# A change to a kernel

A Trainium2 kernel in raw Bass. Each change is traced through the code before it is run; then its result is given, and at the end why.

## The inputs

From the reference program:

~~~python
kernel_name = 'mk_seq_postln_d2_jaxref_r2_342a64'
~~~

The reference program's inputs, by name, type and shape:

~~~text
L0_attn_x: float32 [8, 1024, 512]
L0_attn_Wq: float32 [512, 128]
L0_attn_bq: float32 [128]
L0_attn_Wk: float32 [512, 128]
L0_attn_bk: float32 [128]
L0_attn_Wv: float32 [512, 128]
L0_attn_bv: float32 [128]
L0_attn_Wa: float32 [512, 1]
L0_attn_ba: float32 [1]
L0_attn_Wb: float32 [512, 1]
L0_attn_bb: float32 [1]
L0_attn_Wg: float32 [512, 128]
L0_attn_bg: float32 [128]
L0_attn_Wo: float32 [128, 512]
L0_attn_bo: float32 [512]
L0_ffn_qweights: int32 [6, 512, 512]
L0_ffn_scales: float32 [6, 512, 32]
L0_ffn_biases: float32 [6, 512]
L0_ffn_lora_a: float32 [6, 32, 512]
L0_ffn_lora_b: float32 [6, 512, 32]
L0_ffn_ln_gamma: float32 [3, 512]
L0_ffn_ln_beta: float32 [3, 512]
L1_attn_Wq: float32 [512, 512]
L1_attn_Wkv: float32 [512, 128]
L1_attn_Wk: float32 [128, 512]
L1_attn_Wv: float32 [128, 0]
L1_attn_Wo: float32 [512, 512]
L1_attn_q_g: float32 [32]
L1_attn_k_g: float32 [32]
L1_ffn_U1: float32 [512, 128]
L1_ffn_V1: float32 [128, 2048]
L1_ffn_b1: float32 [2048]
L1_ffn_U2: float32 [2048, 128]
L1_ffn_V2: float32 [128, 512]
L1_ffn_b2: float32 [512]
~~~

## The kernel

This version passes the check below. Parts that the changes do not touch are left out, as marked.

~~~python
import math
from contextlib import ExitStack
import concourse.bass as bass
from concourse import mybir
F32 = mybir.dt.float32
F32R = mybir.dt.float32r
I32 = mybir.dt.int32
U8 = mybir.dt.uint8
ALU = mybir.AluOpType
ACT = mybir.ActivationFunctionType
P = 128
LN_EPS = 1e-5
LO_ROW = 32
def wait(eng, sem, value):
    if isinstance(value, int) and value <= 0:
        return
    eng.wait_ge(sem, value)
def wait_apart(eng, sem, value, settled):
    if not isinstance(value, int):
        value = eng.to_reg(value)
    eng.wait_ge(*settled)
    eng.wait_ge(sem, value)
# ... lines 23 to 36 left out
class KeptInSbuf:
    def __init__(self, nc, w, shape):
        batches, _, dim = shape
# ... lines 40 to 47 left out
        at = self.small_at = self.base + self.LAYERS * layer
        self.ident4 = placed(nc, "kept_ident4", [P, 4, P], F32, at)
# ... lines 50 to 60 left out
        self.x_in = [placed(nc, f"kept_x_in{m}", tile, F32, at + m * size_of(tile)) for m in range(2)]
        self.free_at = at + 2 * size_of(tile)
def delta_rule_and_weights(nc, x, w, consts, masks, x1, q, kept):
# ... lines 64 to 66 left out
    GB = 4
    GROUPS = batches // GB
    CHUNKS = steps // P
    LEVELS = P.bit_length() - 1
    PROJ = 4 * width
    FILLED = 5 + GROUPS
# ... lines 73 to 80 left out
    with nc.cleanup_on_exit(), ExitStack() as ctx:
        at_of = {}
        def lay(at, entries, limit=None):
# ... lines 84 to 95 left out
        gate, khat, bv, DT, A, qkA, qkT, XZ, S, x_in, x_res = ([None] * GROUPS for _ in range(11))
# ... lines 97 to 99 left out
        qkT[0], XZ[0], S[0], a_first = lay(W_at[1], [
            ("qkT0", [P, GB, 3, P], F32), ("XZ0", [P, GB, 2, P], F32), ("S0", [P, GB, 2, P], F32), ("a_first", wide_tile, F32)], W_at[2])
        *W, MnT = lay(W_at[2], [(f"W{i}", wide_tile, F32) for i in range(LEVELS)] + [("MnT", wide_tile, F32)], W_at[3])
# ... lines 103 to 105 left out
        w_lo, xT_hi, xT_lo, x_res[0] = lay(W_at[4], [
            ("w_lo", [P, KT, PROJ], F32R), ("xT_hi", [P, GB, KT, P], F32R), ("xT_lo", [P, GB, KT, P], F32R), ("x_res0", [P, GB, dim], F32)], W_at[6])
        mask, wo_st, sq = lay(kept.b_all_at, [("mask", [P, LEVELS, P], I32), ("wo_st", [P, dim], F32), ("sq", [P, P], F32)], kept.x_in_at)
# ... lines 109 to 121 left out
        ident4 = kept.ident4
        ident = ident4[:, 0, :]
# ... lines 124 to 132 left out
        A_LO = slice(RANK, 2 * RANK)
        def bank(name):
            return ctx.enter_context(nc.psum_tensor(f"delta_{name}", [P, 512], F32))
        p_tr = [bank("p_tr0"), bank("p_tr1")]
        p_pj = [bank("p_pj0"), bank("p_pj1")]
        p_small = bank("p_small")
        p_wide = bank("p_wide")
        p_pair = [bank("p_pair0"), bank("p_pair1")]
        wide = p_wide[:, :].rearrange("p (s n) -> p s n", s=GB)
        small = p_small[:, :].rearrange("p (s n) -> p s n", s=GB)
        pair = [p[:, :].rearrange("p (s z n) -> p s z n", s=2, z=2) for p in p_pair]
        pair4 = [p[:, :].rearrange("p (s n) -> p s n", s=GB) for p in p_pair]
# ... lines 145 to 150 stand in the diff
        p_ab = p_tr[0][:, 0:2 * GB].rearrange("p (s z) -> p s z", z=2)
# ... lines 152 to 158 stand in the diff
        prep_names = """scale_in unit_done small_in b_all_in lb_in la_early_in la_late_in x_first lb_hi_done lb_lo_done la_hi_done la_lo_done lbT_ps lbT_done
            dequant_done rows_used wT_ps W_hi_done W_lo_done""".split()
        w_ = {n: sem(f"weights_{n}") for n in prep_names}
        q_in = [sem(f"weights_q_in{l}") for l in range(QLAYERS)]
        x_in_dma = [sem(f"x_in_dma{g}") for g in range(GROUPS)]
        x_res_dma = [sem(f"x_res_dma{g}") for g in range(GROUPS)]
        block = ctx.enter_context(nc.Block())
        def rows(dram, c, g):
            return dram[g * GB:(g + 1) * GB, bass.ds(c * P, P), :].rearrange("b p d -> p b d")
# ... lines 168 to 189 stand in the diff
        def tail(text):
            order = []
# ... lines 192 to 201 stand in the diff
            dequant.5.0 low.3.2 tile.3.3 dequant.5.1 low.3.3 tile.4.0 dequant.5.2 low.4.0 tile.4.1 dequant.5.3 low.4.1 tile.4.2 low.4.2 tile.4.3 low.4.3
            tile.5.0 low.5.0 tile.5.1 low.5.1 tile.5.2 low.5.2 tile.5.3 low.5.3 whole_banks""")
        RING = [piece[:2] for piece in TAIL if piece[0] in ("lbT", "tile")]
        def ring_bank(*piece):
            return p_tr[RING.index(piece) % 2]
        def ring_free(eng, *piece):
            n = RING.index(piece) - 2
            if n >= 0:
                what, i = RING[n]
                if what == "lbT":
                    eng.wait_ge(w_["lbT_done"], i + 1)
# ... lines 213 to 231 stand in the diff
        @block.sync
        def _(sp):
            sp.dma_start(ident4[:, :, :], consts[:, 0:GB * P].rearrange("p (s n) -> p s n", s=GB)).then_inc(s_["consts_in"], 16)
            sp.dma_start(x_in[0][:, :, :], rows(x, 0, 0)).then_inc(x_in_dma[0], 16)
            sp.wait_ge(s_["w_in"], 16 * 7)
            sp.dma_start(mask[:, :, :], masks.rearrange("p (l n) -> p l n", l=LEVELS)).then_inc(s_["mask_in"], 16)
            for g in range(1, GROUPS):
                sp.dma_start(x_in[g][:, :, :], rows(x, 0, g)).then_inc(x_in_dma[g], 16)
            for g in range(GROUPS):
                sp.dma_start(x_res[g][:, :, :], rows(x, 0, g)).then_inc(x_res_dma[g], 16)
            sp.dma_start(scale[:, :, :, :], q["scales"].rearrange("l (k p) g -> p l k g", p=P)).then_inc(w_["scale_in"], 16)
            sp.dma_start(kept.b_col[:, :, :], q["biases"].rearrange("l (k p) -> p l k", p=P), allow_slow_non_contiguous=True).then_inc(w_["small_in"], 16)
            sp.dma_start(kept.gamma[:, :, :], q["ln_gamma"].rearrange("l (k p) -> p l k", p=P), allow_slow_non_contiguous=True).then_inc(w_["small_in"], 16)
            sp.dma_start(kept.beta[:, :, :], q["ln_beta"].rearrange("l (k p) -> p l k", p=P), allow_slow_non_contiguous=True).then_inc(w_["small_in"], 16)
# ... lines 246 to 258 stand in the diff
                for i in range(3):
                    sp.dma_start(st[i * RANK:(i + 1) * RANK, :, :], q["lora_a"][layers].rearrange("l r d -> r l d")).then_inc(w_[arrived], 16)
            sp.wait_ge(s_["w_hi_done"], 2)
            sp.wait_ge(s_["w_lo_done"], 2)
            sp.wait_ge(s_["w_ab_done"], 2)
# ... lines 264 to 269 stand in the diff
            load_rows(3)
            load_la(la_st_early, slice(0, EARLY), "la_early_in")
            sp.wait_ge(s_["qkT_ps"], GB * GROUPS * CHUNKS)
            sp.wait_ge(s_["kbv_done"], 5 * GROUPS * CHUNKS)
            sp.dma_start(lb[:, :, :], q["lora_b"].rearrange("l (k p) r -> p (l k) r", p=P)).then_inc(w_["lb_in"], 16)
            store(CHUNKS - 1, 0)
            sp.wait_ge(s_["inverse_ps"], 2 * GROUPS * CHUNKS)
            for i, l in enumerate(kept.BIAS_LAYERS):
                sp.dma_start(kept.b_all[:, i, :], q["biases"][l:l + 1, :].to_broadcast([P, dim])).then_inc(w_["b_all_in"], 16)
            sp.wait_ge(s_["PT_ps"], GROUPS * CHUNKS)
            load_la(la_st_late, slice(EARLY, QLAYERS), "la_late_in")
            sp.wait_ge(w_["rows_used"], 1)
            load_rows(4)
            sp.wait_ge(s_["S_done"], GB * GROUPS * CHUNKS)
            sp.wait_ge(s_["x1_out"], 16 * GROUPS)
            for g in range(GROUPS):
                sp.dma_start(kept.x_in[g][:, :, :], rows(x1, 0, g)).then_inc(w_["x_first"], 16)
            sp.wait_ge(w_["rows_used"], 2)
            load_rows(5)
            store(CHUNKS - 1, 1)
# ... lines 290 to 292 left out
            sp.wait_ge(s_["x1_out"], 16 * GROUPS * CHUNKS)
        @block.gpsimd
        def _(pool):
            nc.gpsimd.memset(w_ab[:, :, :].bitcast(F32), 0.0).then_inc(s_["w_ab_zero"], 1)
            nc.gpsimd.memset(minus_half[:, :], -0.5).then_inc(s_["filled"], 1)
            nc.gpsimd.memset(eps[:, :], LN_EPS).then_inc(s_["filled"], 1)
            nc.gpsimd.memset(row_a[:, :], 0.0).then_inc(s_["row_zero"], 1)
            nc.gpsimd.memset(a_rest[:, :, :], 0.0).then_inc(s_["filled"], 1)
            pool.wait_ge(s_["row_zero"], 1)
            nc.gpsimd.memset(row_a[0:1, :], 1.0).then_inc(s_["filled"], 1)
            nc.gpsimd.memset(a_first[:, :, :], 0.0).then_inc(s_["filled"], 1)
# ... lines 304 to 310 stand in the diff
                n = GROUPS * c + g
# ... lines 312 to 317 stand in the diff
                pool.wait_ge(s_["rn_done"], 4 * n + 2 * h + 1)
                pool.wait_ge(s_["ab_done"], n + 1)
                nc.gpsimd.tensor_tensor(rnb[:, half], rn[:, half], ab[:, half, 1], ALU.mult).then_inc(s_["rn_done"], 1)
            def qkA_(c, g, _):
# ... lines 322 to 324 left out
                nc.gpsimd.tensor_tensor(
                    qkA[g][:, :, :, :], qkT[g][:, :, 0:2, :],
                    A[g][:, :, :].unsqueeze(2).to_broadcast([P, GB, 2, P]), ALU.mult).then_inc(s_["qkA_done"], 1)
            def stats_(c, g, s):
# ... lines 329 to 333 left out
            def residual(s):
                def piece(c, g, _):
                    if s == 0:
                        pool.wait_ge(x_res_dma[g], 16 * c + 16)
# ... lines 338 to 344 stand in the diff
                act.dma_start(w_st[:, :, j * P:(j + 1) * P], w[name].rearrange("(k p) c -> p k c", p=P)).then_inc(s_["w_in"], 16)
            for j, name in enumerate(("Wa", "Wb")):
                act.dma_start(w_st[:, :, PROJ + j:PROJ + j + 1], w[name].rearrange("(k p) c -> p k c", p=P), allow_slow_non_contiguous=True).then_inc(s_["w_in"], 16)
            act.dma_start(wo_st[:, :], w["Wo"]).then_inc(s_["w_in"], 16)
            at = 0
            for name in ("bq", "bk", "bv", "bg"):
                size = w[name].shape[0]
                act.dma_start(b_all[:, at:at + size], w[name].unsqueeze(0).to_broadcast([P, size])).then_inc(s_["b_in"], 16)
                at += size
            act.dma_start(bo_all[:, :], w["bo"].unsqueeze(0).to_broadcast([P, dim])).then_inc(s_["bo_in"], 16)
# ... lines 355 to 357 left out
            nc.scalar.activation(w_hi[:, :, :], w_st[:, :, :], ACT.Copy).then_inc(s_["w_hi_done"], 1)
            nc.scalar.activation(wo_hi[:, :], wo_st[:, :], ACT.Copy).then_inc(s_["w_hi_done"], 1)
            act.wait_ge(s_["b_in"], B_IN)
            act.wait_ge(s_["bank_written"], 2)
            def seed(c, g, s):
                n = GROUPS * c + g
                if s < 2:
                    wait(act, s_["z_done"], GB * (n - 1) - 1 + s)
# ... lines 366 to 368 left out
            def xT(c, g, s):
# ... lines 370 to 372 left out
            def square(c, g, s):
# ... lines 374 to 378 left out
            def copy_(c, g, s):
                nc.scalar.activation(qkv[:, s, :], p_pj[s % 2][:, 0:3 * P], ACT.Copy)
                nc.scalar.activation(gate[g][:, s, :], p_pj[s % 2][:, 3 * P:4 * P], ACT.Sigmoid).then_inc(s_["proj_done"], 1)
            def ab_(c, g, _):
                act.wait_ge(s_["ab_ps"], GROUPS * c + g + 1)
                nc.scalar.activation(ab_low[:, :, :], p_ab_parts[LO_ROW:, :, :], ACT.Copy).then_inc(s_["ab_low_done"], 1)
# ... lines 385 to 387 left out
            def decay(c, g, _):
                act.wait_ge(s_["abT_ps"], GROUPS * c + g + 1)
                nc.scalar.activation(ab[:, :, :], p_ab, ACT.Copy).then_inc(s_["ab_done"], 1)
            def U(c, g, _):
                act.wait_ge(s_["UT_ps"], GROUPS * c + g + 1)
                nc.scalar.activation(UT[:, :, :], pair4[1], ACT.Copy).then_inc(s_["UT_done"], 1)
            def qkT_(c, g, s):
                act.wait_ge(s_["qkT_ps"], GB * (GROUPS * c + g) + s + 1)
                nc.scalar.activation(qkT[g][:, s, :, :], p_tr[s % 2][:, 0:3 * P].rearrange("p (j n) -> p j n", j=3),
                                     ACT.Copy).then_inc(s_["qkT_done"], 1)
# ... lines 398 to 415 stand in the diff
                nc.scalar.activation(lb3[:, part, 0:2, :], lb[:, part, :].unsqueeze(2).to_broadcast([P, 2 * KT, 2, RANK]), ACT.Copy).then_inc(w_["lb_hi_done"], 1)
            def la_hi(c, g, l):
                act.wait_ge(w_["la_early_in" if l < EARLY else "la_late_in"], 48)
                nc.scalar.activation(of_layer(la_early, la_late, l), of_layer(la_st_early, la_st_late, l), ACT.Copy).then_inc(w_["la_hi_done"], 1)
            def lbT_(c, g, l):
                act.wait_ge(w_["lbT_ps"], l + 1)
                nc.scalar.activation(of_layer(lbT_early, lbT_late, l), ring_bank("lbT", l)[0:STACK, :], ACT.Copy).then_inc(w_["lbT_done"], 1)
            def tile(c, g, i):
# ... lines 424 to 430 stand in the diff
            dve.wait_ge(s_["w_hi_done"], 2)
            nc.vector.tensor_tensor(w_lo[:, :, :], w_st[:, :, 0:PROJ], as_f32(w_hi[:, :, 0:PROJ]), ALU.subtract).then_inc(s_["w_lo_done"], 1)
# ... lines 433 to 436 left out
            settled = (s_["filled"], FILLED)
            dve.wait_ge(*settled)
            def xT(c, g, s):
# ... lines 440 to 442 left out
            def ab_(c, g, _):
                dve.wait_ge(s_["ab_low_done"], GROUPS * c + g + 1)
                nc.vector.tensor_tensor(ab_sum[:, :, :], p_ab_row, ab_low[:, :, :], ALU.add).then_inc(s_["ab_sum_done"], 1)
            def root(c, g, h):
# ... lines 447 to 450 left out
            def decay(c, g, _):
# ... lines 452 to 454 left out
                nc.vector.tensor_tensor_scan(DT[g][:, :, :].rearrange("p s n -> p (s n)"), p_wide[:, :],
                                             ident4[:, :, :].rearrange("p s n -> p (s n)"), 0.0, ALU.mult, ALU.add).then_inc(s_["scan_done"], 1)
            def kh(c, g, h):
                n = GROUPS * c + g
                half = slice(2 * h, 2 * h + 2)
# ... lines 460 to 462 left out
                nc.vector.tensor_tensor(kb[:, half, :], k, rnb[:, half].unsqueeze(2).to_broadcast([P, 2, P]), ALU.mult).then_inc(s_["kbv_done"], 1)
                nc.vector.tensor_tensor(khat[g][:, half, :], k, rn[:, half].unsqueeze(2).to_broadcast([P, 2, P]), ALU.mult).then_inc(s_["kbv_done"], 1)
            def A_(c, g, _):
                n = GROUPS * c + g
                dve.wait_ge(s_["a_first_done"], n + 1)
                nc.vector.tensor_tensor_scan(A[g][:, :, :].rearrange("p s n -> p (s n)"), p_wide[:, :],
                                             a_first[:, :, :].rearrange("p s n -> p (s n)"), 0.0, ALU.mult, ALU.add).then_inc(s_["scan_done"], 1)
            def bv_(c, g, _):
                nc.vector.tensor_tensor(bv[g][:, :, :], qkv[:, :, 2 * P:3 * P], ab[:, :, 1:2].to_broadcast([P, GB, P]), ALU.mult).then_inc(s_["kbv_done"], 1)
            def MnT_(c, g, h):
# ... lines 473 to 491 stand in the diff
                dve.wait_ge(s_["KS_ps"], n + 1)
                nc.vector.tensor_tensor(bR[:, :, :], bv[g][:, :, :], wide, ALU.subtract).then_inc(s_["bR_done"], 1)
            def U(c, g, _):
                dve.wait_ge(s_["U_ps"], GROUPS * c + g + 1)
                nc.vector.tensor_tensor(wU[:, :, :], pair4[0], DT[g][:, :, P - 1:P].to_broadcast([P, GB, P]), ALU.mult).then_inc(s_["wU_done"], 1)
            def PT_(c, g, _):
                dve.wait_ge(s_["PT_ps"], GROUPS * c + g + 1)
                nc.vector.tensor_tensor(PT[:, :, :], wide, DT[g][:, :, :], ALU.mult).then_inc(s_["PT_done"], 1)
            def O(c, g, _):
# ... lines 501 to 503 left out
                for s in range(GB):
                    dve.wait_ge(s_["S_ps"], 2 * n + s // 2 + 1)
                    nc.vector.scalar_tensor_tensor(S[g][:, s, :, :], S[g][:, s, :, :], A[g][:, s, P - 1:P], pair[s // 2][:, s % 2, :, :],
                                                   ALU.mult, ALU.add).then_inc(s_["S_done"], 1)
            def ogT(c, g, _):
# ... lines 509 to 517 left out
            def stats_(c, g, s):
# ... lines 519 to 523 left out
            def norm(c, g, s):
# ... lines 525 to 533 left out
            def dequant(c, g, i):
# ... lines 535 to 537 left out
                nc.vector.scalar_tensor_tensor(tile, tile.bitcast(I32), QUANT_STEP, scale[:, l, k, :].unsqueeze(2).to_broadcast([P, QGROUPS, dim // QGROUPS]),
                                               ALU.subtract, ALU.mult).then_inc(w_["dequant_done"], 1)
            def lb_lo(c, g, _):
                dve.wait_ge(w_["lb_hi_done"], 3)
                nc.vector.tensor_tensor(lb3[:, :, 2, :], lb[:, :, :], as_f32(lb3[:, :, 0, :]), ALU.subtract).then_inc(w_["lb_lo_done"], 1)
            def la_lo(c, g, l):
                dve.wait_ge(w_["la_hi_done"], l + 1)
                la = of_layer(la_early, la_late, l)[A_LO, :]
                nc.vector.tensor_tensor(la, of_layer(la_st_early, la_st_late, l)[A_LO, :], as_f32(la), ALU.subtract).then_inc(w_["la_lo_done"], 1)
            def low(c, g, i):
# ... lines 548 to 554 stand in the diff
            pe.wait_ge(s_["consts_in"], 16)
            pe.wait_ge(s_["filled"], FILLED)
            mm = nc.tensor.matmul
            for i in range(2):
                mm(p_pj[i][:, :], ident, ident4[:, :, :].rearrange("p s n -> p (s n)"), start=True, stop=True).then_inc(s_["bank_written"], 1)
            def xT(c, g, s):
                n = GROUPS * c + g
                if s == 0:
                    pe.wait_ge(x_in_dma[g], 16 * c + 16)
                if s >= 2:
                    pe.wait_ge(s_["xT_lo_done"], GB * n + s - 1)
                for k in range(KT):
                    last = nc.tensor.transpose(tr4[s % 2][:, k, :], x_in[g][:, s, k * P:(k + 1) * P], ident)
                last.then_inc(s_["xT_ps"], 1)
            def proj(c, g, s):
                n = GROUPS * c + g
                if isinstance(n, int) and n == s == 0:
# ... lines 572 to 582 left out
            def ab_(c, g, _):
# ... lines 584 to 591 left out
            def decay(c, g, _):
                n = GROUPS * c + g
                settled = (s_["filled"], FILLED)
# ... lines 595 to 602 left out
            def qkT_(c, g, s):
# ... lines 604 to 612 left out
                for j, src in enumerate((qkv[:, s, 0:P], kb[:, s, :], khat[g][:, s, :])):
                    last = nc.tensor.transpose(p_tr[s % 2][:, j * P:(j + 1) * P], src, ident)
                last.then_inc(s_["qkT_ps"], 1)
            def kk(c, g, h):
                n = GROUPS * c + g
                pe.wait_ge(s_["qkT_done"], GB * n + 2 * h + 2)
                for s in (2 * h, 2 * h + 1):
                    last = mm(kk_halves[h][:, s % 2, :], qkT[g][:, s, 2, :], qkT[g][:, s, 1, :], start=True, stop=True)
                last.then_inc(s_["kk_ps"], 1)
            def M(c, g, h):
                n = GROUPS * c + g
                pe.wait_ge(s_["MnT_done"], 2 * n + h + 1)
                if h == 0:
                    pe.wait_ge(s_["scan_done"], 2 * n + 2)
# ... lines 627 to 664 stand in the diff
                wait(pe, s_["S_done"], GB * (n - 1))
                for s in range(GB):
                    last = mm(wide[:, s, :], qkA[g][:, s, 1, :], S[g][:, s, 1, :], start=True, stop=True)
                last.then_inc(s_["KS_ps"], 1)
            def U(c, g, _):
                n = GROUPS * c + g
                pe.wait_ge(s_["inverse_done"], 2 * n + 2)
                pe.wait_ge(s_["bR_done"], n + 1)
                for s in range(GB):
                    last = mm(pair4[1][:, s, :], bR[:, s, :], XZ[g][:, s, 1, :], start=True, stop=True)
                last.then_inc(s_["UT_ps"], 1)
                for s in range(GB):
                    last = mm(pair4[0][:, s, :], XZ[g][:, s, 1, :], bR[:, s, :], start=True, stop=True)
                last.then_inc(s_["U_ps"], 1)
            def PT_(c, g, _):
                pe.wait_ge(s_["UT_done"], GROUPS * c + g + 1)
                for s in range(GB):
                    last = mm(wide[:, s, :], UT[:, s, :], qkT[g][:, s, 0, :], start=True, stop=True)
                last.then_inc(s_["PT_ps"], 1)
            def O(c, g, _):
# ... lines 685 to 699 left out
            def ogT(c, g, _):
# ... lines 701 to 720 left out
                    last = nc.tensor.transpose(ring_bank("lbT", l)[0:STACK, k * P:(k + 1) * P], as_f32(lb3[:, KT * l + k, :, :]).rearrange("p c r -> p (c r)"), ident)
                last.then_inc(w_["lbT_ps"], 1)
            def tile(c, g, i):
# ... lines 724 to 728 left out
                for k in range(KT):
                    last = mm(out[:, k * P:(k + 1) * P], rows_of[l % 4][:, k, j * P:(j + 1) * P], ident, start=k == 0, stop=False, is_transpose=True, skip_group_check=True)
# ... lines 731 to 736 left out
                   skip_group_check=True).then_inc(w_["wT_ps"], 1)
            def whole_banks(c, g, _):
# ... lines 739 to 745 stand in the diff
    KT = dim // P
    LAYERS = kept.LAYERS
    BLOCKS = LAYERS // 2
    R = kept.R
    RT = R // P
    STREAMS = 2
    STEPS = chunk_steps // P
    assert dim == 512 and RT == KT == 4 and STREAMS * RT == batches and BLOCKS == 3
    with nc.cleanup_on_exit(), ExitStack() as ctx:
        at = [kept.free_at]
        def sb(name, shape, dt=F32):
            made = placed(nc, f"quant_{name}", shape, dt, at[0])
            at[0] += size_of(shape)
# ... lines 759 to 762 left out
        W_hi, W_lo, x_in, b_all, b_col, gamma, beta = kept.W_hi, kept.W_lo, kept.x_in, kept.b_all, kept.b_col, kept.gamma, kept.beta
        BIAS_LAYERS = kept.BIAS_LAYERS
        ident = kept.ident4[:, 0, :]
        def per_stream(name, shape, dt=F32):
            return [sb(f"{name}{m}", shape, dt) for m in range(STREAMS)]
        x_in_dma = [sem(f"x_in_dma_{m}") for m in range(STREAMS)]
        y_in_dma = [sem(f"y_in_dma_{m}") for m in range(STREAMS)]
        x3 = x3.rearrange("(b t) d -> b t d", b=batches)
        def rows(dram, t, m):
            return dram[m * RT:(m + 1) * RT, bass.ds(t * P, P), :].rearrange("b p d -> p b d")
# ... lines 773 to 777 left out
        stats = per_stream("stats", [P, RT, 6])
# ... lines 779 to 784 left out
        S = [{n: sem(f"{n}_{m}") for n in names} for m in range(STREAMS)]
        filled = sem("filled")
# ... lines 787 to 789 left out
        ORDER = []
        def put(stage, m, b, parts, behind=0):
# ... lines 792 to 822 left out
        def moved(order, piece, after):
            order = [p for p in order if p != piece]
# ... lines 825 to 832 left out
        def run(eng, stages, order):
            for what, m, b, i, behind in order:
                if not behind and what in stages:
                    stages[what](0, m, b, i)
            with eng.Fori(1, STEPS) as t:
                for what, m, b, i, behind in order:
                    if what in stages:
                        stages[what](t - behind, m, b, i)
            for what, m, b, i, behind in order:
                if behind and what in stages:
                    stages[what](STEPS - 1, m, b, i)
        PRODUCTS = [piece for piece in ORDER if piece[0] in ("up", "down", "leave")]
        assert len(PRODUCTS) % len(lin) == 0
        lin_of = {piece[:4]: lin[n % len(lin)] for n, piece in enumerate(PRODUCTS)}
        def lin_free(eng, t, *piece):
            n = [p[:4] for p in PRODUCTS].index(piece) - len(lin)
            what, m, b, i, behind = PRODUCTS[n]
            t = t + PRODUCTS[n + len(lin)][4] - behind - (n < 0)
            signal, count = {"up": ("lin_read", RT * (BLOCKS * t + b) + i + 1),
# ... lines 852 to 854 left out
        SEED_AHEAD = 2
        ORDER_ACT = []
        for n, piece in enumerate(ORDER):
            if piece in PRODUCTS:
                what, m, b, i, behind = PRODUCTS[(PRODUCTS.index(piece) + SEED_AHEAD) % len(PRODUCTS)]
# ... lines 860 to 869 left out
        def _(sp):
            def load(t, m):
                sp.wait_ge(S[m]["z_ps"], RT * t)
                sp.dma_start(x_in[m][:, :, :], rows(x1, t, m)).then_inc(x_in_dma[m], 16)
            def load_residual(t, m):
                sp.wait_ge(S[m]["yT_ps"], KT * BLOCKS * (t + 1))
                sp.dma_start(y[m][:, :, :], rows(x1, t, m)).then_inc(y_in_dma[m], 16)
            def store(t, m):
                sp.wait_ge(S[m]["x3_done"], RT * t + RT)
                sp.dma_start(rows(x3, t, m), y[m][:, :, :]).then_inc(S[m]["x_out"], 16)
# ... lines 880 to 1081 left out
def low_rank_mlp_layer(nc, x3, w, consts, out):
# ... lines 1083 to 1085 left out
    FT = HIDDEN // P
    R = 512
    RT = R // P
    STEPS = rows_total // R
    LAG = 3
    RING = LAG + 1
# ... lines 1092 to 1095 left out
    with nc.cleanup_on_exit(), ExitStack() as ctx:
# ... lines 1097 to 1100 left out
        def bank(name):
# ... lines 1102 to 1108 left out
        ident = sb("ident", [P, P])
        eps = sb("eps", [P, RT])
        minus_half = sb("minus_half", [P, RT])
        def pair(name, shape, dt=F32):
            return [sb(f"{name}{i}", shape, dt) for i in range(2)]
        x_in = pair("x_in", [P, RT, dim])
        x_res = pair("x_res", [P, RT, dim])
# ... lines 1116 to 1124 left out
        stats = sb("stats", [P, RT, 6])
# ... lines 1126 to 1135 left out
        s_ = {n: sem(n) for n in names}
        x_in_dma, x_res_dma, x_out = [[sem(f"{n}{i}") for i in range(2)] for n in ("x_in_dma", "x_res_dma", "x_out")]
        w_in = {n: sem(f"{n}_in") for n in shapes}
        FILLED = (s_["filled"], 2)
        block = ctx.enter_context(nc.Block())
        def rows(dram, u):
            return dram[bass.ds(u * R, R), :].rearrange("(r p) d -> p r d", p=P)
# ... lines 1143 to 1155 left out
        def _(sp):
# ... lines 1157 to 1164 left out
            def load(t, i):
                sp.wait_ge(s_["xT_ps"], KT * (2 * t + i - 1))
                sp.dma_start(x_in[i][:, :, :], rows(x3, 2 * t + i)).then_inc(x_in_dma[i], 16)
            def store(t, i):
                sp.wait_ge(s_["x_done"], RT * (2 * t + i + 1))
                sp.dma_start(rows(out, 2 * t + i), z[i][:, :, :]).then_inc(x_out[i], 16)
# ... lines 1171 to 1185 left out
        def _(pool):
# ... lines 1187 to 1195 left out
            def residual(t, i):
                pool.wait_ge(x_res_dma[i], 16 * t + 16)
                for r in range(RT):
                    nc.gpsimd.tensor_tensor(x_res[i][:, r, :], x_res[i][:, r, :], b2_all[:, :], ALU.add).then_inc(s_["res_done"], 1)
# ... lines 1200 to 1215 left out
        def _(act):
# ... lines 1217 to 1230 left out
            def step(t, i, first, last):
                u = 2 * t + i
                for f in range(FT):
                    if f == LAG and not first:
                        leave_q(u - 1, 1 - i)
                    n, at = FT * u + f, f % RING
# ... lines 1237 to 1256 left out
        def _(dve):
# ... lines 1258 to 1283 left out
            def step(t, i, first, last):
                u = 2 * t + i
                for f in range(FT):
                    if f == LAG and not first:
                        leave_q(u - 1, 1 - i)
                    n, at = FT * u + f, f % RING
# ... lines 1290 to 1413 left out
~~~

## The check

Each version is built for the chip and then run in the instruction-level simulator with its race detector on. The run must end, and the outputs must be finite and agree with the reference within bounds. A version can fail by a data race, a semaphore race, a deadlock, NaN or inf, wrong values, a read of memory that it has not written, or a refusal by the build. The simulator fills memory that was never written with NaN and refuses most reads of bytes that still belong to an earlier tile.

## Change 1, to the kernel above

~~~diff
--- before.py
+++ after.py
@@ -145,6 +145,14 @@
         tr4 = [p[:, :].rearrange("p (s n) -> p s n", s=GB) for p in p_tr]
         halves = [p[:, 0:2 * P].rearrange("p (s n) -> p s n", s=2) for p in (p_wide, p_tr[1])]
         kk_halves = [p[:, 0:2 * P].rearrange("p (s n) -> p s n", s=2) for p in (p_small, p_tr[0])]
+        def of_level(columns, i):
+            return columns.rearrange("p s (n z b) -> p s n z b", z=2, b=2 ** i)
+        def first(columns, i):
+            return of_level(columns, i)[:, :, :, 0, :]
+        def second(columns, i):
+            return of_level(columns, i)[:, :, :, 1, :]
+        def packed(bank, i):
+            return bank[:, :, 0:P // 2].rearrange("p s (n b) -> p s n b", b=2 ** i)
         p_ab_row = p_tr[0][0:2, :].rearrange("p (s n) -> p s n", s=GB)
         p_ab_parts = p_tr[0][0:LO_ROW + 2, :].rearrange("p (s n) -> p s n", s=GB)
         p_a0 = p_tr[1][:, 0:GB]
@@ -152,7 +160,7 @@
         names = """consts_in mask_in w_ident w_in b_in bo_in res_done w_hi_done w_lo_done w_ab_zero w_ab_done ab_low_done ab_sum_done bank_written seeded filled
             xT_ps xT_hi_done xT_lo_done ab_ps ab_row_done abT_ps row_zero proj_ps sq_done floor_done proj_done ab_done rn_done kbv_done
             qkT_ps qkT_done abc_ps a_first_done scan_done qkA_done kk_ps MnT_done M_ps W0_done
-            Y_ps W_done Z_ps Z_done X_ps X_done inverse_ps inverse_done KS_ps bR_done U_ps UT_ps wU_done UT_done PT_ps PT_done
+            x_ident Y_ps W_done Z_ps Z0_done Z1_done X_ps X_done inverse_ps inverse_done KS_ps bR_done U_ps UT_ps wU_done UT_done PT_ps PT_done
             S_ps S_done O_ps og_done ogT_ps ogT_hi_done ogT_lo_done attn_ps z_done stats_done mv_done
             veps_done rstd_done x1_done x1_out""".split()
         s_ = {n: sem(n) for n in names}
@@ -168,22 +176,32 @@
         def order(text):
             pieces = []
             for word in text.split():
-                what, i = word.rstrip("'").split(".")
-                pieces.append((what, int(i), word.endswith("'")))
+                what, *i = word.rstrip("'").split(".")
+                i = tuple(int(v) for v in i)
+                pieces.append((what, i if len(i) > 1 else i[0], word.count("'")))
             return pieces
         ORDER = order("""
-            xT.0 xT.1 KS.0' proj.0 sq.0 copy.0 U.0' xT.2 proj.1 sq.1 copy.1 PT.0' xT.3 S.0' O.0' ab.0 root.0 proj.2 sq.2 copy.2 ogT.0' decay.0 kh.0
+            bv.0' xT.0 xT.1 KS.0' proj.0 stats.0'' stats.1'' stats.2'' sq.0 copy.0 U.0' xT.2 proj.1 norm.0'' stats.3'' norm.1'' sq.1 copy.1 PT.0' xT.3 norm.2'' norm.3''
+            S.0' O.0' ab.0 root.0 proj.2 sq.2 copy.2 ogT.0' decay.0 kh.0
             proj.3 sq.3 root.1 qkT.0 qkT.1 copy.3 attn.0' A.0 kh.1 kk.0 attn.1' MnT.0 qkT.2 qkT.3 qkA.0 z.0' M.0 W0.0 attn.2' z.1' kk.1 attn.3' MnT.1 M.1 W0.1
-            Y.1 bv.0 z.2' X.1 Y.2 z.3' stats.0' X.2 Y.3 stats.1' norm.0' X.3 Y.4 stats.2' norm.1' X.4 Y.5 stats.3' norm.2' X.5 Y.6 norm.3' inverse.6""")
+            Y.1.0 T.0 Y.1.1 T.1 X.1.0 Z.1.0 X.1.1 z.2'
+            Y.2.0 Z.1.1 Y.2.1 X.2.0 Z.2.0 X.2.1 z.3'
+            Y.3.0 Z.2.1 Y.3.1 X.3.0 Z.3.0 X.3.1
+            Y.4.0 Z.3.1 Y.4.1 X.4.0 Z.4.0 X.4.1
+            Y.5.0 Z.4.1 Y.5.1 X.5.0 Z.5.0 X.5.1
+            Y.6.0 Z.5.1 Y.6.1 inverse.0 inverse.1""")
         def dequants(*tiles):
-            return [("dequant", tile, False) for tile in tiles]
-        MORE = {("KS", 0, True): [("unit", 0, False)] + dequants((0, 0), (0, 1), (0, 2)),
-                ("xT", 3, False): dequants((0, 3), (1, 0), (1, 1)),
-                ("ab", 0, False): dequants((1, 2), (1, 3), (2, 0), (2, 1), (2, 2), (2, 3))}
+            return [("dequant", tile, 0) for tile in tiles]
+        MORE = {("KS", 0, 1): [("unit", 0, 0)] + dequants((0, 0), (0, 1), (0, 2)),
+                ("xT", 3, 0): dequants((0, 3), (1, 0), (1, 1)),
+                ("ab", 0, 0): dequants((1, 2), (1, 3), (2, 0), (2, 1), (2, 2), (2, 3))}
         for i in range(EARLY):
-            MORE["X", i + 2, False] = [("la_hi", i, False)]
+            MORE["X", (i + 2, 1), 0] = [("la_hi", i, 0)]
         for i in range(3):
-            MORE["Y", i + 4, False] = [("lb_hi", i, False)]
+            MORE["Y", (i + 4, 0), 0] = [("lb_hi", i, 0)]
+        for i in range(GB):
+            MORE["X", (i + 2, 0), 0] = [("stats", i, 1)]
+            MORE["Z", (i + 2, 1), 0] = [("norm", i, 1)]
         ORDER_LAST = []
         for piece in ORDER:
             ORDER_LAST += [piece] + MORE.get(piece, [])
@@ -192,10 +210,10 @@
             for word in text.split():
                 what, *i = word.split(".")
                 i = tuple(int(v) for v in i)
-                order.append((what, i if len(i) > 1 else i[0] if i else 0, True))
+                order.append((what, i if len(i) > 1 else i[0] if i else 0, 1))
             return order
         TAIL = tail("""
-            lb_lo KS lbT.0 lbT.1 la_lo.0 la_lo.1 U tile.0.0 PT dequant.3.0 tile.0.1 low.0.0 S dequant.3.1 low.0.1 tile.0.2 O low.0.2 tile.0.3
+            bv lb_lo KS lbT.0 lbT.1 la_lo.0 la_lo.1 U tile.0.0 PT dequant.3.0 tile.0.1 low.0.0 S dequant.3.1 low.0.1 tile.0.2 O low.0.2 tile.0.3
             ogT low.0.3 lbT.2 lbT.3 attn.0 tile.1.0 attn.1 z.0 stats.0 low.1.0 tile.1.1 attn.2 z.1 stats.1 norm.0 low.1.1 tile.1.2 attn.3 z.2 stats.2 norm.1 la_lo.2
             low.1.2 tile.1.3 z.3 stats.3 norm.2 la_lo.3 low.1.3 tile.2.0 norm.3 la_hi.4 la_hi.5 dequant.3.2 low.2.0 tile.2.1 dequant.3.3 low.2.1 tile.2.2
             dequant.4.0 low.2.2 tile.2.3 dequant.4.1 low.2.3 lbT.4 lbT.5 tile.3.0 la_lo.4 dequant.4.2 low.3.0 tile.3.1 la_lo.5 dequant.4.3 low.3.1 tile.3.2
@@ -213,19 +231,17 @@
                 else:
                     eng.wait_ge(w_["W_lo_done"], KT * i[0] + i[1] + 1)
         def run(eng, pieces):
-            def preparation(c, g, prior, order=ORDER):
-                for what, i, recurrence in order:
-                    if what in pieces and not recurrence:
-                        pieces[what](c, g, i)
-                    elif what in pieces and prior is not None:
-                        pieces[what](*prior, i)
-            preparation(0, 0, None)
-            preparation(0, 1, (0, 0))
+            def preparation(*rounds, order=ORDER):
+                for what, i, behind in order:
+                    if what in pieces and behind < len(rounds):
+                        pieces[what](*rounds[behind], i)
+            preparation((0, 0))
+            preparation((0, 1), (0, 0))
             with eng.Fori(1, CHUNKS - 1) as c:
-                preparation(c, 0, (c - 1, 1))
-                preparation(c, 1, (c, 0))
-            preparation(CHUNKS - 1, 0, (CHUNKS - 2, 1))
-            preparation(CHUNKS - 1, 1, (CHUNKS - 1, 0), ORDER_LAST)
+                preparation((c, 0), (c - 1, 1), (c - 1, 0))
+                preparation((c, 1), (c, 0), (c - 1, 1))
+            preparation((CHUNKS - 1, 0), (CHUNKS - 2, 1), (CHUNKS - 2, 0))
+            preparation((CHUNKS - 1, 1), (CHUNKS - 1, 0), (CHUNKS - 2, 1), order=ORDER_LAST)
             for what, i, _ in TAIL:
                 if what in pieces:
                     pieces[what](CHUNKS - 1, 1, i)
@@ -246,13 +262,21 @@
             def store(c, g):
                 wait(sp, s_["x1_done"], GB * (GROUPS * c + g + 1))
                 sp.dma_start(rows(x1, c, g), z[:, :, :]).then_inc(s_["x1_out"], 16)
-            with sp.Fori(0, CHUNKS - 1) as c:
+            def load(c, g):
+                wait(sp, s_["xT_ps"], GB * (GROUPS * c + g - 1))
+                sp.dma_start(x_in[g][:, :, :], rows(x, c, g)).then_inc(x_in_dma[g], 16)
+            def load_residual(c, g):
+                sp.dma_start(x_res[g][:, :, :], rows(x, c, g)).then_inc(x_res_dma[g], 16)
+            with sp.Fori(0, CHUNKS - 2) as c:
                 for g in range(GROUPS):
-                    wait(sp, s_["xT_ps"], GB * (GROUPS * c + g + 1))
-                    sp.dma_start(x_in[g][:, :, :], rows(x, c + 1, g)).then_inc(x_in_dma[g], 16)
+                    load(c + 1, g)
                 for g in range(GROUPS):
                     store(c, g)
-                    sp.dma_start(x_res[g][:, :, :], rows(x, c + 1, g)).then_inc(x_res_dma[g], 16)
+                    load_residual(c + 1, g)
+            for g in range(GROUPS):
+                load(CHUNKS - 1, g)
+            store(CHUNKS - 2, 0)
+            load_residual(CHUNKS - 1, 0)
             def load_rows(l):
                 sp.dma_start(rows_of[l % 4][:, :, :].bitcast(I32), q["qweights"][l].rearrange("(k p) d -> p k d", p=P)).then_inc(q_in[l], 16)
             def load_la(st, layers, arrived):
@@ -264,6 +288,8 @@
             load_rows(0)
             sp.wait_ge(s_["xT_ps"], GB * (GROUPS * CHUNKS - 1))
             load_rows(1)
+            store(CHUNKS - 2, 1)
+            load_residual(CHUNKS - 1, 1)
             sp.wait_ge(s_["xT_ps"], GB * GROUPS * CHUNKS)
             load_rows(2)
             sp.wait_ge(s_["proj_ps"], GB * GROUPS * CHUNKS)
@@ -304,7 +330,7 @@
             for g in range(GROUPS):
                 nc.gpsimd.memset(S[g][:, :, :, :], 0.0).then_inc(s_["filled"], 1)
             pool.wait_ge(s_["consts_in"], 16)
-            for i in range(LEVELS):
+            for i in range(1, LEVELS):
                 nc.gpsimd.tensor_copy(W[i][:, :, :], ident4[:, :, :]).then_inc(s_["w_ident"], 1)
             pool.wait_ge(s_["filled"], FILLED)
             def root(c, g, h):
@@ -312,6 +338,12 @@
                 half = slice(2 * h, 2 * h + 2)
                 pool.wait_ge(s_["floor_done"], 2 * n + h + 1)
                 nc.gpsimd.tensor_tensor(rn[:, half], ss_floor[:, half], minus_half[:, half], ALU.pow).then_inc(s_["rn_done"], 1)
+            def identity(c, g, h):
+                n = GROUPS * c + g
+                if h == 0:
+                    if not isinstance(n, int) or n > 1:
+                        wait_apart(pool, s_["Y_ps"], 2 * (LEVELS - 1) * (n - 1), (s_["filled"], FILLED))
+                    nc.gpsimd.tensor_copy(XZ[g][:, :, 0, :], ident4[:, :, :]).then_inc(s_["x_ident"], 1)
             def kh(c, g, h):
                 n = GROUPS * c + g
                 half = slice(2 * h, 2 * h + 2)
@@ -338,7 +370,7 @@
                     nc.gpsimd.tensor_tensor(x_res[g][:, s, :], x_res[g][:, s, :], bo_all[:, :], ALU.add).then_inc(s_["res_done"], 1)
                 return piece
             pool.wait_ge(s_["bo_in"], 16)
-            run(pool, {"KS": residual(0), "U": residual(1), "PT": residual(2), "S": residual(3), "root": root, "kh": kh, "qkA": qkA_, "stats": stats_})
+            run(pool, {"KS": residual(0), "U": residual(1), "PT": residual(2), "S": residual(3), "xT": identity, "root": root, "kh": kh, "qkA": qkA_, "stats": stats_})
         @block.scalar
         def _(act):
             for j, name in enumerate(("Wq", "Wk", "Wv", "Wg")):
@@ -398,18 +430,23 @@
             def ogT(c, g, _):
                 act.wait_ge(s_["ogT_ps"], GROUPS * c + g + 1)
                 nc.scalar.activation(ogT_hi[:, :, :], small, ACT.Copy).then_inc(s_["ogT_hi_done"], 1)
-            def Y(c, g, i):
-                for h in range(2):
-                    act.wait_ge(s_["Z_ps"], 2 * ((LEVELS - 1) * (GROUPS * c + g) + i - 1) + h + 1)
-                    nc.scalar.activation(XZ[g][:, 2 * h:2 * h + 2, 1, :], pair[h][:, :, 1, :], ACT.Copy).then_inc(s_["Z_done"], 1)
-            def X(c, g, i):
-                for h in range(2):
-                    act.wait_ge(s_["X_ps"], 2 * ((LEVELS - 2) * (GROUPS * c + g) + i - 1) + h + 1)
-                    nc.scalar.activation(XZ[g][:, 2 * h:2 * h + 2, 0, :], pair[h][:, :, 0, :], ACT.Copy).then_inc(s_["X_done"], 1)
-            def inverse(c, g, _):
-                for h in range(2):
-                    act.wait_ge(s_["inverse_ps"], 2 * (GROUPS * c + g) + h + 1)
-                    nc.scalar.activation(XZ[g][:, 2 * h:2 * h + 2, 1, :], pair[h][:, :, 0, :], ACT.Copy).then_inc(s_["inverse_done"], 1)
+            def T(c, g, h):
+                if h == 1:
+                    act.wait_ge(s_["Z_ps"], 2 * (LEVELS - 1) * (GROUPS * c + g) + h + 1)
+                    nc.scalar.activation(XZ[g][:, 2 * h:2 * h + 2, 1, :], kk_halves[h], ACT.Copy).then_inc(s_["Z1_done"], 1)
+            def Z(c, g, at):
+                i, h = at
+                if h == 1:
+                    act.wait_ge(s_["Z_ps"], 2 * ((LEVELS - 1) * (GROUPS * c + g) + i) + h + 1)
+                    nc.scalar.activation(second(XZ[g][:, 2 * h:2 * h + 2, 1, :], i), packed(kk_halves[h], i), ACT.Copy).then_inc(s_["Z1_done"], 1)
+            def X(c, g, at):
+                i, h = at
+                act.wait_ge(s_["X_ps"], 2 * ((LEVELS - 2) * (GROUPS * c + g) + i - 1) + h + 1)
+                nc.scalar.activation(first(XZ[g][:, 2 * h:2 * h + 2, 0, :], i), packed(pair[h][:, :, 0, :], i), ACT.Copy).then_inc(s_["X_done"], 1)
+            def inverse(c, g, h):
+                act.wait_ge(s_["inverse_ps"], 2 * (GROUPS * c + g) + h + 1)
+                nc.scalar.activation(second(XZ[g][:, 2 * h:2 * h + 2, 1, :], LEVELS - 1), packed(pair[h][:, :, 0, :], LEVELS - 1),
+                                     ACT.Copy).then_inc(s_["inverse_done"], 1)
             def lb_hi(c, g, i):
                 act.wait_ge(w_["lb_in"], 16)
                 part = slice(2 * KT * i, 2 * KT * (i + 1))
@@ -424,7 +461,7 @@
                 l, j = i
                 act.wait_ge(w_["wT_ps"], KT * l + j + 1)
                 nc.scalar.activation(kept.W_hi[l][:, j, :], ring_bank("tile", i)[:, :], ACT.Copy).then_inc(w_["W_hi_done"], 1)
-            run(act, {"xT": xT, "ab": ab_, "decay": decay, "sq": square, "copy": copy_, "U": U, "qkT": qkT_, "ogT": ogT, "Y": Y, "X": X, "inverse": inverse,
+            run(act, {"xT": xT, "ab": ab_, "decay": decay, "sq": square, "copy": copy_, "U": U, "qkT": qkT_, "ogT": ogT, "T": T, "Z": Z, "X": X, "inverse": inverse,
                       "lb_hi": lb_hi, "la_hi": la_hi, "lbT": lbT_, "tile": tile})
         @block.vector
         def _(dve):
@@ -473,19 +510,31 @@
                 n = GROUPS * c + g
                 two = slice(2 * h, 2 * h + 2)
                 dve.wait_ge(s_["kk_ps"], 2 * n + h + 1)
+                if h == 0:
+                    dve.wait_ge(s_["x_ident"], n + 1)
                 dve.wait_ge(s_["scan_done"], 2 * n + 1)
                 nc.vector.scalar_tensor_tensor(MnT[:, two, :], kk_halves[h], -1.0, DT[g][:, two, :], ALU.mult, ALU.mult).then_inc(s_["MnT_done"], 1)
             def W0(c, g, h):
+                n = GROUPS * c + g
                 if isinstance(c, int) and (c, g, h) == (0, 0, 0):
-                    dve.wait_ge(s_["w_ident"], LEVELS)
+                    dve.wait_ge(s_["w_ident"], LEVELS - 1)
                     dve.wait_ge(s_["mask_in"], 16)
-                wait_apart(dve, s_["M_ps"], 2 * (GROUPS * c + g) + h + 1, settled)
-                nc.vector.copy_predicated(W[0][:, 2 * h:2 * h + 2, :], mask[:, 0:1, :].to_broadcast([P, 2, P]), halves[h]).then_inc(s_["W0_done"], 1)
-            def Y(c, g, i):
-                for h in range(2):
-                    wait_apart(dve, s_["Y_ps"], 2 * ((LEVELS - 1) * (GROUPS * c + g) + i - 1) + h + 1, settled)
-                    nc.vector.copy_predicated(W[i][:, 2 * h:2 * h + 2, :], mask[:, i:i + 1, :].to_broadcast([P, 2, P]),
-                                              halves[h]).then_inc(s_["W_done"], 1)
+                wait_apart(dve, s_["M_ps"], 2 * n + h + 1, settled)
+                nc.vector.copy_predicated(XZ[g][:, 2 * h:2 * h + 2, 0, :], mask[:, 0:1, :].to_broadcast([P, 2, P]), halves[h]).then_inc(s_["W0_done"], 1)
+            def Y(c, g, at):
+                i, h = at
+                wait_apart(dve, s_["Y_ps"], 2 * ((LEVELS - 1) * (GROUPS * c + g) + i - 1) + h + 1, settled)
+                nc.vector.copy_predicated(first(W[i][:, 2 * h:2 * h + 2, :], i), first(mask[:, i:i + 1, :], i).to_broadcast([P, 2, P // 2 >> i, 1 << i]),
+                                          packed(halves[h], i)).then_inc(s_["W_done"], 1)
+            def T(c, g, h):
+                if h == 0:
+                    dve.wait_ge(s_["Z_ps"], 2 * (LEVELS - 1) * (GROUPS * c + g) + h + 1)
+                    nc.vector.tensor_copy(XZ[g][:, 2 * h:2 * h + 2, 1, :], kk_halves[h]).then_inc(s_["Z0_done"], 1)
+            def Z(c, g, at):
+                i, h = at
+                if h == 0:
+                    dve.wait_ge(s_["Z_ps"], 2 * ((LEVELS - 1) * (GROUPS * c + g) + i) + h + 1)
+                    nc.vector.tensor_copy(second(XZ[g][:, 2 * h:2 * h + 2, 1, :], i), packed(kk_halves[h], i)).then_inc(s_["Z0_done"], 1)
             def KS(c, g, _):
                 n = GROUPS * c + g
                 dve.wait_ge(s_["kbv_done"], 5 * n + 5)
@@ -548,7 +597,7 @@
                 l, j = i
                 dve.wait_ge(w_["W_hi_done"], KT * l + j + 1)
                 nc.vector.tensor_tensor(kept.W_lo[l][:, j, :], ring_bank("tile", i)[:, :], as_f32(kept.W_hi[l][:, j, :]), ALU.subtract).then_inc(w_["W_lo_done"], 1)
-            run(dve, {"xT": xT, "ab": ab_, "root": root, "decay": decay, "kh": kh, "A": A_, "bv": bv_, "MnT": MnT_, "W0": W0, "Y": Y, "KS": KS, "U": U, "PT": PT_, "O": O,
+            run(dve, {"xT": xT, "ab": ab_, "root": root, "decay": decay, "kh": kh, "A": A_, "bv": bv_, "MnT": MnT_, "W0": W0, "Y": Y, "T": T, "Z": Z, "KS": KS, "U": U, "PT": PT_, "O": O,
                       "ogT": ogT, "z": z_, "stats": stats_, "norm": norm, "unit": unit_, "dequant": dequant, "lb_lo": lb_lo, "la_lo": la_lo, "low": low})
         @block.tensor
         def _(pe):
@@ -627,38 +676,50 @@
                 for s in (2 * h, 2 * h + 1):
                     last = nc.tensor.transpose(halves[h][:, s % 2, :], MnT[:, s, :], ident)
                 last.then_inc(s_["M_ps"], 1)
-            def Y(c, g, i):
+            def Y(c, g, at):
+                i, h = at
                 n = GROUPS * c + g
                 if i == 1:
-                    wait(pe, s_["S_done"], GB * n)
-                for h in range(2):
-                    if i == 1:
-                        pe.wait_ge(s_["W0_done"], 2 * n + h + 1)
-                    else:
-                        pe.wait_ge(s_["X_done"], 2 * ((LEVELS - 2) * n + i - 2) + h + 1)
-                    X = W[0] if i == 1 else XZ[g][:, :, 0, :]
-                    for s in (2 * h, 2 * h + 1):
-                        last = mm(halves[h][:, s % 2, :], MnT[:, s, :], X[:, s, :], start=True, stop=True)
-                    last.then_inc(s_["Y_ps"], 1)
-                    for s in (2 * h, 2 * h + 1):
-                        last = nc.tensor.transpose(pair[h][:, s % 2, 1, :], X[:, s, :], ident)
-                    last.then_inc(s_["Z_ps"], 1)
-            def X(c, g, i):
-                e = 2 * ((LEVELS - 1) * (GROUPS * c + g) + i - 1)
-                for h in range(2):
-                    pe.wait_ge(s_["Z_done"], e + h + 1)
-                    pe.wait_ge(s_["W_done"], e + h + 1)
-                    for s in (2 * h, 2 * h + 1):
-                        last = mm(pair[h][:, s % 2, 0, :], XZ[g][:, s, 1, :], W[i][:, s, :], start=True, stop=True)
-                    last.then_inc(s_["X_ps"], 1)
-            def inverse(c, g, i):
-                e = 2 * ((LEVELS - 1) * (GROUPS * c + g) + i - 1)
-                for h in range(2):
-                    pe.wait_ge(s_["Z_done"], e + h + 1)
-                    pe.wait_ge(s_["W_done"], e + h + 1)
-                    for s in (2 * h, 2 * h + 1):
-                        last = mm(pair[h][:, s % 2, 0, :], W[i][:, s, :], XZ[g][:, s, 1, :], start=True, stop=True)
-                    last.then_inc(s_["inverse_ps"], 1)
+                    if h == 0:
+                        wait(pe, s_["S_done"], GB * n)
+                    pe.wait_ge(s_["W0_done"], 2 * n + h + 1)
+                else:
+                    pe.wait_ge(s_["X_done"], 2 * ((LEVELS - 2) * n + i - 2) + h + 1)
+                two = slice(2 * h, 2 * h + 2)
+                X, out = first(XZ[g][:, two, 0, :], i), packed(halves[h], i)
+                for s in range(2):
+                    last = mm(out[:, s], MnT[:, 2 * h + s, :], X[:, s], start=True, stop=True)
+                last.then_inc(s_["Y_ps"], 1)
+            def T(c, g, h):
+                for s in range(2):
+                    last = nc.tensor.transpose(kk_halves[h][:, s, :], XZ[g][:, 2 * h + s, 0, :], ident)
+                last.then_inc(s_["Z_ps"], 1)
+            def X(c, g, at):
+                i, h = at
+                e = (LEVELS - 1) * (GROUPS * c + g) + i
+                pe.wait_ge(s_["Z1_done" if h else "Z0_done"], e)
+                pe.wait_ge(s_["W_done"], 2 * e - 1 + h)
+                two = slice(2 * h, 2 * h + 2)
+                W_first, out = first(W[i][:, two, :], i), packed(pair[h][:, :, 0, :], i)
+                for s in range(2):
+                    last = mm(out[:, s], XZ[g][:, 2 * h + s, 1, :], W_first[:, s], start=True, stop=True)
+                last.then_inc(s_["X_ps"], 1)
+            def Z(c, g, at):
+                i, h = at
+                two = slice(2 * h, 2 * h + 2)
+                Z_second, out = second(XZ[g][:, two, 1, :], i), packed(kk_halves[h], i)
+                for s in range(2):
+                    last = mm(out[:, s], W[i][:, 2 * h + s, :], Z_second[:, s], start=True, stop=True)
+                last.then_inc(s_["Z_ps"], 1)
+            def inverse(c, g, h):
+                e = (LEVELS - 1) * (GROUPS * c + g) + LEVELS - 1
+                pe.wait_ge(s_["Z1_done" if h else "Z0_done"], e)
+                pe.wait_ge(s_["W_done"], 2 * e - 1 + h)
+                two = slice(2 * h, 2 * h + 2)
+                Z_second, out = second(XZ[g][:, two, 1, :], LEVELS - 1), packed(pair[h][:, :, 0, :], LEVELS - 1)
+                for s in range(2):
+                    last = mm(out[:, s], W[LEVELS - 1][:, 2 * h + s, :], Z_second[:, s], start=True, stop=True)
+                last.then_inc(s_["inverse_ps"], 1)
             def KS(c, g, _):
                 n = GROUPS * c + g
                 pe.wait_ge(s_["qkA_done"], n + 1)
@@ -739,7 +800,7 @@
                 pe.wait_ge(s_["S_done"], GB * (GROUPS * c + g + 1))
                 for out in (p_small, p_wide, *p_pair):
                     mm(out[:, :], la_late[:, 0, 0:P], lbT_late[:, 0, :], start=True, stop=True)
-            run(pe, {"xT": xT, "ab": ab_, "proj": proj, "decay": decay, "qkT": qkT_, "kk": kk, "M": M, "Y": Y, "X": X, "inverse": inverse,
+            run(pe, {"xT": xT, "ab": ab_, "proj": proj, "decay": decay, "qkT": qkT_, "kk": kk, "M": M, "Y": Y, "T": T, "Z": Z, "X": X, "inverse": inverse,
                      "KS": KS, "U": U, "PT": PT_, "S": S_, "O": O, "ogT": ogT, "attn": attn, "lbT": lbT_, "tile": tile, "whole_banks": whole_banks})
 def quantised_mlp_steps(nc, x1, w, x3, kept):
     batches, chunk_steps, dim = x1.shape
~~~

### Trace

1. Hunks in order.
- New views `of_level`, `first`, `second` split 128 columns into half-blocks of 2^i; `packed` groups the first `P // 2` columns of a bank's slot into blocks of 2^i. `Z_done` becomes `Z0_done`/`Z1_done`, and `x_ident` is new.
- `order` now parses pairs and a count of primes (0, 1 or 2 rounds behind). `bv.0` moves to the front as `bv.0'`, and `stats`/`norm` become two rounds behind. `Y`, `X`, `Z`, `T`, `inverse` are split by half. `MORE` is re-keyed.
- `TAIL` gains a leading `bv`, and `run` passes up to three rounds.
- SP: `load`, `load_residual`, the loop is one chunk shorter, the rest is unrolled.
- Pool: W[1..6] only, and `identity` fills slot 0 of `XZ[g]`.
- ACT/DVE/PE: new `T`, `Z`, `X`, `Y`, `inverse`, on banks `p_small`, `p_tr[0]`, `p_wide`, `p_tr[1]`, `p_pair`.

2. Pool `identity`. LEVELS is 7. Does it overwrite slot 0 while an earlier round still reads it? The wait is `Y_ps >= 12 * (n - 1)`. `Y` increments 12 times a round (i = 1..6, h = 0, 1), so this covers every round up to n-2, the last user of the same g. `T` reads slot 0 before `Y.2` on PE, and matmuls complete in program order by the Trainium skill's TensorE page. ACT's writes of slot 0 are waited for by `Y` through `X_done`. `MnT_` waits `x_ident >= n + 1` before `W0` on the same engine. The overwrite is ordered.

3. Z counts. `T` plus `Z.1`..`Z.5` give 6 increments a round for each half. `X.i.h` on PE waits `e = 6n + i`: for i = 1 that is after `T`, for i = 5 after `Z.4`. `inverse` waits 6n + 6, after `Z.5`. `W_done >= 2e - 1 + h`, with 12 a round: n = 0, i = 1, h = 0 gives 1, and h = 1 gives 2. On ACT `Z_ps >= 2*(6n + i) + 2` for h = 1: `T` gives 2 a round, `Z.1` the next 2. The counts agree.

4. Bank reuse. `Z.i.h` on PE overwrites `kk_halves[h]` after `X.i.h` waited for that half's copy. The next round's `xT.0` writes `p_tr[0]`, last read by ACT in `Z.5.1`; `inverse.1` waited `Z1_done` on PE before it. `xT.1` writes `p_tr[1]`, last read by `Y.6.1` on DVE, covered by the `W_done` wait in `inverse.1`. `pair` is guarded at `Y.1.0` by `S_done`. `T.0` follows `Y.1.0`, whose `W0_done` comes after DVE's `MnT` read of `p_small`. The `attn` body is left out, so its bank cannot be checked.

5. Slot 1: PE `X.i.h` reads `XZ[..., 1, :]`, and the copy of `Z.i.h` writes it after a `Z_ps` that PE issues later. Ordered by that wait.

6. SP loads. `load(c+1, g)` waits `GB*(2(c+1) + g - 1)` = `GB*(2c + g + 1)`, the old count. `store(c, 0)` needs `norm''` of (c, 0), which runs in round (c+1, 0), whose x_in is loaded just before. `store(c, 1)` needs round (c+1, 1), also loaded. `store(CHUNKS-2, 1)` needs `norm''` in round (CHUNKS-1, 1), and SP sits there with x_in already loaded. No cycle here.

7. `bv` moved; who waits on its increment? `kh` gives two increments per half, so 4 a round, and `bv_` gives the fifth; DVE's `KS` agrees with `5 * n + 5`. In the body, `bv.0'` comes first on DVE and `KS'` later, so that use is met. But SP also has an unchanged line: `sp.wait_ge(s_["kbv_done"], 5 * GROUPS * CHUNKS)`, directly before the DMA of `lb` that increments `lb_in`.

8. When is 5 * GROUPS * CHUNKS reached? In ORDER_LAST, `bv.0'` serves the prior round (CHUNKS-1, 0). The last round (CHUNKS-1, 1) adds only its 4 from `kh`. The count stands at 5*GROUPS*CHUNKS - 1 until `bv` in TAIL runs, which is after all of ORDER_LAST on DVE. In the old order `bv.0` stood between `Y.1` and `z.2` of the same round, so the total was reached early.

9. Who needs `lb` before TAIL? `MORE["Y", (i + 4, 0), 0] = [("lb_hi", i, 0)]` places `lb_hi` 0 right after `Y.4.0` in ORDER_LAST. The key matches: `Y.4.0` parses to ("Y", (4, 0), 0). On ACT `lb_hi` begins with `act.wait_ge(w_["lb_in"], 16)`. ACT's following pieces in the text are `Z.3.1`, then `X.4.0`.

10. Can DVE get to TAIL without ACT? PE's `Y.5.0` waits `X_done >= 2*(5n + 3) + 1` = 10n + 7. `X` has 10 increments a round, so 10n + 7 is `X.4.0`, which ACT issues after `lb_hi`. Even before that, PE's `X.4.1` needs `Z1_done` from `Z.3.1`, also behind `lb_hi`. DVE's `Y.5.0` waits a `Y_ps` that PE cannot give, so DVE never reaches TAIL's `bv`.

11. The ring: ACT waits `lb_in`; SP waits `kbv_done`; DVE's last `bv` is behind `Y.5.0`; that needs PE's `Y.5.0`, which needs ACT's `X.4.0`. Does any other line load `lb` or increment `lb_in`? The only printed one is SP's. Could left-out lines 460 to 462 in `kh` add a kbv increment? Then the total would be above 5 a round, and `KS`'s wait of `5 * n + 5` would no longer mean `bv` done; the printed constants fit exactly 5. The ring does not depend on timing.

12. Remaining places. `MORE` keys: `la_hi` on ("X", (i+2, 1)), `stats` on ("X", (i+2, 0)), `norm` on ("Z", (i+2, 1)); all exist up to 5 for i ≤ 3, and they do not collide. The new operands are views with at most three free dims; GpSimd touches only SBUF (`XZ`, `ident4`).

13. Weighing: the earlier rounds order their accesses on the printed lines, with `attn`'s bank the unseen part. The ring at `lb_hi` in the last round is certain on every schedule. The forecast is a hang in round (CHUNKS-1, 1), with ACT on `lb_in` and SP on `kbv_done` one short.

Verdict before the run: it deadlocks (chance of passing: 4 in 100).

### Result

The version deadlocked.

~~~text
DeadlockException: Deadlock detected!
simulate(): machine quiescent with 30 timeline(s) still parked — deadlock:
  core 0 I-1349: parked on SemWait { wait: SyncWait { sync_type: semaphore, id: 177, ant_name: Some("delta_weights_lb_in"), wait_mode: sem_ge_imm, wait_value: Some(16), wait_reg: None }, receive_overhead_ns: 8 }
  core 0 I-248: parked on SemWait { wait: SyncWait { sync_type: semaphore, id: 129, ant_name: Some("delta_kbv_done"), wait_mode: sem_ge_imm, wait_value: Some(80), wait_reg: None }, receive_overhead_ns: 0 }
  core 0 I-2491: parked on SemWait { wait: SyncWait { sync_type: semaphore, id: 141, ant_name: Some("delta_Y_ps"), wait_mode: sem_ge_imm, wait_value: Some(189), wait_reg: None }, receive_overhead_ns: 7 }
[cut]
~~~

## Trying a fix

Steps 7 to 11 found it. `delta_weights_lb_in` 16 is ACT's `lb_hi`; `delta_kbv_done` 80 is SP's 5 * 16, standing at 79; `delta_Y_ps` 189 is 12 * 15 + 9, DVE's `Y.5.0`. The last `bv` must precede that, keeping SP's wait whole. The list is cut.

~~~diff
--- before.py
+++ after.py
@@ -203,4 +203,5 @@
             MORE["X", (i + 2, 0), 0] = [("stats", i, 1)]
             MORE["Z", (i + 2, 1), 0] = [("norm", i, 1)]
+        MORE["Y", (1, 1), 0] = [("bv", 0, 0)]
         ORDER_LAST = []
         for piece in ORDER:
@@ -214,5 +215,5 @@
             return order
         TAIL = tail("""
-            bv lb_lo KS lbT.0 lbT.1 la_lo.0 la_lo.1 U tile.0.0 PT dequant.3.0 tile.0.1 low.0.0 S dequant.3.1 low.0.1 tile.0.2 O low.0.2 tile.0.3
+            lb_lo KS lbT.0 lbT.1 la_lo.0 la_lo.1 U tile.0.0 PT dequant.3.0 tile.0.1 low.0.0 S dequant.3.1 low.0.1 tile.0.2 O low.0.2 tile.0.3
             ogT low.0.3 lbT.2 lbT.3 attn.0 tile.1.0 attn.1 z.0 stats.0 low.1.0 tile.1.1 attn.2 z.1 stats.1 norm.0 low.1.1 tile.1.2 attn.3 z.2 stats.2 norm.1 la_lo.2
             low.1.2 tile.1.3 z.3 stats.3 norm.2 la_lo.3 low.1.3 tile.2.0 norm.3 la_hi.4 la_hi.5 dequant.3.2 low.2.0 tile.2.1 dequant.3.3 low.2.1 tile.2.2
~~~

In the last round `bv` now follows `Y.1.1` on DVE, its old place, after the four `kh` increments. `kbv_done` reaches 80 before `lb_hi` is needed, still once per round, and `lb` is loaded only after the last `bv`. All earlier rounds keep the deferred `bv`. The remaining risk is a race or a second deadlock behind this one: the guards of `qkv` in `sq`, and the bodies of `z_` and `norm`, are left out. Chance of passing: 80 in 100.

The patched version passed the check.

The run confirms that no ring is left and that races and values pass in the simulator; the patched version was not run on a chip. The patch cures the fault, with SP's wait for 80 whole, and gives up only the last round's deferral of `bv`. "must precede that" holds only while `lb_hi` 0 stays ahead of `X.4.0` on ACT. The forecast's `qkv` guard in `sq` is a guess at left-out lines.

## Why change 1 failed

The deciding rule comes from the code: a wait cannot be met when its last increment is queued behind something that needs that wait. Before the change `bv.0` stood after `Y.1` in its own round, ahead of every `lb_hi`, so SP's total never depended on `TAIL`. A chip would hang too (not run); the Trainium skill's hang page lists unsatisfiable semaphore waits as a cause.

The trace in hindsight. Steps 8 to 11 decided it, and they hold: the count one short, `lb_hi` in the middle of the last round, PE's dependence on ACT, and the closed ring.

Step 7's five increments a round passed over left-out lines 460 to 462, which step 11 then took up; the wait value 80 and the patched version's pass fit five. Step 4 left `attn`'s bank open, and no step asked what keeps `copy` from overwriting `qkv` before the moved `bv.0'` reads it. For `copy.0` no printed line orders that, though a left-out wait may, so step 13 says too much when it names `attn`'s bank as the only unseen part. The patched version has the same order there and passes in the simulator, which does not show which line orders it.

To carry over. When a piece is moved into a later round, recount every wait that counts its increments, above all one on the full total in the last round, also on other queues, and check that nothing ahead of the piece's new place needs what that wait releases.
